# A change to a kernel

A Trainium2 kernel in Tile for eight cores. Each change is traced through the code before it is run; then its result is given, and at the end why.

## The inputs

From the reference program:

~~~python
kernel_name = 'mk_vit_tower_cls_d1_tok_img1024_r4_543267'
~~~

The reference program's inputs, by name, type and shape, before any split over the cores:

~~~text
x: bfloat16 [32, 3, 96, 96]
cls_tok: bfloat16 [1, 1, 256]
L0_tok_cls_token: bfloat16 [1, 1, 256]
L0_tok_cls_pos_embedding: bfloat16 [1, 1, 256]
L0_tok_ln1_g: bfloat16 [768]
L0_tok_ln1_b: bfloat16 [768]
L0_tok_W: bfloat16 [768, 256]
L0_tok_bias: bfloat16 [256]
L0_tok_ln2_g: bfloat16 [256]
L0_tok_ln2_b: bfloat16 [256]
L0_attn_W: bfloat16 [768, 256]
L0_attn_b: bfloat16 [768]
L0_ffn_centroids: bfloat16 [8, 256]
L0_ffn_ln_g: bfloat16 [8, 256]
L0_ffn_ln_b: bfloat16 [8, 256]
L0_ffn_w1: bfloat16 [8, 1024, 256]
L0_ffn_b1: bfloat16 [8, 1024]
L0_ffn_w2: bfloat16 [8, 256, 1024]
L0_ffn_b2: bfloat16 [8, 256]
~~~

## The kernel

This version passes the check below.

~~~python
import numpy as np
import ml_dtypes
from concourse import mybir
import concourse.bass as bass
BF = mybir.dt.bfloat16
F32 = mybir.dt.float32
FR = mybir.dt.float32r
F16 = mybir.dt.float16
OP = mybir.AluOpType
ACTF = mybir.ActivationFunctionType
AX = mybir.AxisListType
G8 = [list(range(8))]
CORES = ("core_a", "core_b", "hbm")
EPS = 1e-5
CAP = 48
NB = CAP // 16
T = 38
def input_shard_spec():
    return {
        "x": (CORES, None, None, None),
        "L0_ffn_ln_g": (CORES, None),
        "L0_ffn_ln_b": (CORES, None),
        "L0_ffn_w1": (CORES, None, None),
        "L0_ffn_b1": (CORES, None),
        "L0_ffn_w2": (CORES, None, None),
        "L0_ffn_b2": (CORES, None),
    }
def _consts():
    pos = np.arange(36)
    hy, wx = pos // 6, pos % 6
    omega = (1.0 / np.float32(10000.0) ** (np.arange(64, dtype=np.float32) / np.float32(63))).astype(np.float32)
    xx = wx[:, None].astype(np.float32) * omega[None]
    yy = hy[:, None].astype(np.float32) * omega[None]
    pe36 = np.concatenate([np.sin(xx), np.cos(xx), np.sin(yy), np.cos(yy)], 1)
    pe = np.zeros((128, 256), np.float32)
    t_of = np.arange(128) % 64
    i_of = np.arange(128) // 64
    valid = t_of < T
    for i in range(2):
        pe[64 * i + 2:64 * i + 38] = pe36
    nd = np.zeros((2, 128), np.float32)
    for b in range(2):
        nd[b] = valid & ((t_of >= 2) | ((b == 0) & (i_of == 0)))
    dup = lambda b, p: t_of[p] < 2 and not (b == 0 and i_of[p] == 0)
    L = np.zeros((3, 128, 128), np.float32)
    for li, (bs, bd) in enumerate(((0, 0), (0, 1), (1, 1))):
        for p in range(128):
            if not valid[p]:
                continue
            if dup(bd, p):
                if t_of[p] == 1 and bs == 0:
                    L[li, 0, p] = 1.0
                continue
            for q in range(128):
                if nd[bs, q] and (bs < bd or q < p):
                    L[li, q, p] = 1.0
    mask = np.zeros((128, T), np.float32)
    maskt = np.zeros((128, T), np.float32)
    delta = np.zeros((128, T), np.float32)
    s_of = np.arange(T)
    for p in range(128):
        t = t_of[p]
        if t < T:
            mask[p] = np.where(s_of > t, -1e30, 0.0)
            maskt[p] = np.where(t > s_of, -1e30, 0.0)
            delta[p, t] = 1.0
    bones = (i_of[:, None] == i_of[None, :]).astype(np.float32)
    ind = np.zeros((128, 384), np.float32)
    patch = (t_of >= 2) & valid
    ind[0, 0:128] = 1.0
    ind[1, 128:256] = patch
    ind[2, 256:384] = patch
    ind[3, 256:384] = t_of == 0
    ind[4, 256:384] = t_of == 1
    ind[5, 256:384] = t_of == 1
    pe_hi = pe.astype(ml_dtypes.bfloat16).astype(np.float32)
    pe_lo = pe - pe_hi
    row0 = np.zeros((128, 256), np.float32)
    row0[0, 0:128] = 1.0
    row0[0, 128:256] = ~valid
    e256 = np.tile(256.0 * np.arange(8), (128, 1))
    cb = np.concatenate([np.eye(128), ind, pe_hi, pe_lo, row0, mask, maskt, delta, bones, L[0], L[1], L[2], nd[0][:, None], nd[1][:, None], e256], 1)
    kmask = np.zeros((128, 4), np.float32)
    for p in range(128):
        kmask[p, (p % 64) // 16] = 1.0
    cf = np.concatenate([kmask, (nd.T - 1.0) * 1e4, np.tile(8.0 - np.arange(8), (128, 1)), np.eye(128)], 1)
    io = np.tile((256 * np.arange(8)[:, None] + np.arange(CAP)[None]).reshape(-1), (128, 1))
    return cb.astype(ml_dtypes.bfloat16), cf.astype(np.float32), io.astype(np.float16)
def kernel(tc, ins, outs):
    nc = tc.nc
    ET = mybir.EngineType
    with tc.sbuf_pool(name="sb", bufs=1) as pool, tc.psum_pool(name="ps", bufs=8) as pp:
        with tc.manual_schedule(engines={ET.PE, ET.DVE, ET.Activation}):
            _body(tc, nc, ins, outs, pool, pp)
def _body(tc, nc, ins, outs, pool, pp):
    ins = {k: v[(slice(None),) * len(v.shape)] for k, v in ins.items()}
    out = outs[0][:, :, :]
    cb_np, cf_np, io_np = _consts()
    cb_d = nc.inline_tensor(cb_np, name="cbf")
    cf_d = nc.inline_tensor(cf_np, name="cf32")
    io_d = nc.inline_tensor(io_np, name="cio")
    V, S, P, PE, Y = nc.vector, nc.scalar, nc.gpsimd, nc.tensor, nc.sync
    R2 = range(2)
    def sb(shape, dt, name):
        return pool.tile(shape, dt, name=name)
    def ps1(shape, dt, name):
        return pp.tile(shape, dt, name=name, tag="g")
    xt = sb([72, 16, 96], BF, "xt")
    xw = sb([72, 6, 16, 16], BF, "xw")
    idb = sb([128, 128], BF, "idb")
    W = sb([128, 2, 3, 256], BF, "W")
    NCB = cb_np.shape[1]
    cb = sb([128, NCB - 128], BF, "cb")
    cf = sb([128, cf_np.shape[1]], F32, "cf")
    io = sb([128, 8 * CAP], F16, "io")
    wq = sb([128, 6, 256], BF, "wq")
    w1 = sb([128, 8, 256], BF, "w1")
    w2 = sb([128, 2, 1024], BF, "w2")
    gb1 = sb([128, 2, 2, 3], BF, "gb1")
    vec = sb([6, 256], BF, "vec")
    rows = sb([128, 1024], BF, "rows")
    cen = sb([8, 256], BF, "cen")
    fgb = sb([128, 2, 2], BF, "fgb")
    fb1 = sb([128, 8], BF, "fb1")
    zb = sb([128, 128], BF, "zb")
    onesr = sb([128, 128], FR, "onesr")
    xT = sb([128, 6, 4, 64], FR, "xT")
    xsq = sb([128, 6, 4, 64], FR, "xsq")
    gW = sb([128, 6, 258], FR, "gW")
    V.memset(zb[:], 0.0)
    V.memset(rows[:], 0.0)
    S.dma_start(out=idb[:], in_=cb_d[:, 0:128])
    Y.dma_start(out=xt[:], in_=ins["x"].rearrange("b c (h p) w -> (b c h) p w", p=16))
    S.dma_start(out=gb1[:, 0], in_=ins["L0_tok_ln1_g"].rearrange("(a q c) -> q a c", a=2, c=3))
    Y.dma_start(out=W[:], in_=ins["L0_tok_W"].rearrange("(a q c) d -> q a c d", a=2, c=3))
    S.dma_start(out=gb1[:, 1], in_=ins["L0_tok_ln1_b"].rearrange("(a q c) -> q a c", a=2, c=3))
    S.preload_act_table_set("natural_log_exp_and_others")
    Y.dma_start(out=cb[:], in_=cb_d[:, 128:NCB])
    for j, (nm_, ap) in enumerate((("L0_tok_bias", None), ("L0_tok_ln2_g", None), ("L0_tok_ln2_b", None), ("cls_tok", 0), ("L0_tok_cls_token", 0), ("L0_tok_cls_pos_embedding", 0))):
        P.dma_start(out=vec[j:j + 1], in_=ins[nm_].unsqueeze(0) if ap is None else ins[nm_][0])
    Y.dma_start(out=wq[:], in_=ins["L0_attn_W"].rearrange("(n p) c -> p n c", p=128))
    Y.dma_start(out=rows[0:1, 0:768], in_=ins["L0_attn_b"].unsqueeze(0))
    Y.dma_start(out=cf[:], in_=cf_d[:, :])
    Y.dma_start(out=fgb[:, 0, :], in_=ins["L0_ffn_ln_g"][0].rearrange("(n p) -> p n", p=128))
    Y.dma_start(out=fgb[:, 1, :], in_=ins["L0_ffn_ln_b"][0].rearrange("(n p) -> p n", p=128))
    Y.dma_start(out=w1[:], in_=ins["L0_ffn_w1"][0].rearrange("(n p) d -> p n d", p=128))
    Y.dma_start(out=cen[:], in_=ins["L0_ffn_centroids"])
    Y.dma_start(out=w2[:], in_=ins["L0_ffn_w2"][0].rearrange("(n p) f -> p n f", p=128))
    Y.dma_start(out=io[:], in_=io_d[:, :])
    Y.dma_start(out=fb1[:], in_=ins["L0_ffn_b1"][0].rearrange("(n p) -> p n", p=128))
    Y.dma_start(out=rows[0:1, 768:1024], in_=ins["L0_ffn_b2"])
    o = 0
    def cut(n):
        nonlocal o
        o += n
        return cb[:, o - n:o]
    ind = cut(384)[0:6]
    peh, pel = cut(256), cut(256)
    e0 = cut(128)
    inv0 = cut(128)
    mask, maskt, delta = cut(T), cut(T), cut(T)
    bones = cut(128)
    Lm = [cut(128) for _ in range(3)]
    ndc = [cut(1), cut(1)]
    e256 = cut(8)
    kmask = cf[:, 0:4]
    ndb = cf[:, 4:6]
    e8 = cf[:, 6:14]
    idf = cf[:, 14:142]
    xTp = xT[:].rearrange("p c b t -> p (c b) t")
    xsp = xsq[:].rearrange("p c b t -> p (c b) t")
    V.memset(xTp[:, :, 0:2].bitcast(F32), 0.0)
    V.memset(xTp[:, :, 38:64].bitcast(F32), 0.0)
    V.memset(xsp[:, :, 0:2].bitcast(F32), 0.0)
    V.memset(onesr[:].bitcast(F32), 1.0)
    V.memset(gW[:, :, 256:258].bitcast(F32), 1.0)
    epst = sb([128, 2], F32, "epst")
    V.memset(epst[:, 0:1], EPS)
    V.memset(epst[:, 1:2], EPS * EPS)
    P.memset(xsp[:, :, 38:64].bitcast(F32), 0.0)
    Vt = [sb([128, 16, 17], BF, f"Vt{b}") for b in R2]
    pat = sb([128, 16, 17], BF, "pat")
    P.memset(pat[:], 0.0)
    P.memset(pat[0:1, :, 16:17], 1.0)
    for b in R2:
        P.memset(Vt[b][:, :, 16:17], 1.0)
    wi = [0]
    def warm(n):
        d = ps1([128, 128], F32, f"warm{wi[0]}")
        wi[0] += 1
        for _ in range(n):
            PE.matmul(d[:], lhsT=zb[:], rhs=zb[:], start=True, stop=True)
    warm(26)
    xps = [ps1([128, 3, 4, 36], F32, f"xps{a}") for a in range(2)]
    xtv = xt[:].rearrange("q p (w z) -> q w p z", w=6)
    V.tensor_copy(xw[:, 0:3], xtv[:, 0:3])
    V.tensor_copy(xw[:, 3:6], xtv[:, 3:6])
    g1f = sb([128, 6], F32, "g1f")
    S.copy(g1f[:], gb1[:, 0].rearrange("p a c -> p (a c)"))
    Wv = W[:].rearrange("p a c d -> p (a c) d")
    b1f = gb1[:, 1].rearrange("p a c -> p (a c)")
    for a in range(2):
        for w in range(6):
            PE.matmul(xps[a][:, :, :, w::6].rearrange("p c b h -> p b c h"), lhsT=xw[:, w, a * 8:a * 8 + 8].rearrange("q p z -> q (p z)"),
                      rhs=idb[0:72, 0:72], start=True, stop=True)
    def gwv(k):
        V.tensor_scalar(gW[:, k, 0:256], Wv[:, k], g1f[:, k:k + 1], None, OP.mult)
    def gws(k):
        S.activation(gW[:, k, 0:256], Wv[:, k], ACTF.Copy, scale=g1f[:, k:k + 1])
    def xte(k):
        V.tensor_copy(xT[:, 3 * k:3 * k + 3, :, 2:38], xps[k][:])
    def xse(k):
        S.activation(xsq[:, 3 * k:3 * k + 3, :, 2:38], xps[k][:], ACTF.Square)
    gwv(0), gwv(1), xte(0), gwv(2), xte(1)
    gws(3), gws(4), gws(5), xse(0), xse(1)
    ccp = ps1([128, 256], F32, "ccp")
    cbP = ccp[:]
    for k in range(6):
        PE.matmul(cbP, lhsT=b1f[:, k:k + 1].broadcast_to([128, 128]), rhs=Wv[:, k], start=(k == 0), stop=False)
    def rsq(dst, var, eps=None, scale=1.0, bias=0.0):
        S.activation(dst, var, ACTF.Ln, bias=epst[:, 0:1] if eps is None else eps, scale=scale)
        S.activation(dst, dst, ACTF.Exp, scale=-0.5, bias=bias)
    def each(shape, dt, name):
        return [sb(shape, dt, f"{name}{b}") for b in R2]
    F = [128, 256]
    C1 = [128, 1]
    nm, msq, var, r1, r2, ra = (each(C1, F32, n) for n in ("nm", "msq", "var", "r1", "r2", "ra"))
    u, z, wg, h, att, h1 = (each(F, F32, n) for n in ("u", "z", "wg", "h", "att", "hh"))
    st = [[sb([128, 6], F32, f"st{s}{b}") for b in R2] for s in range(3)]
    mv = [[sb([128, 2], F32, f"mv{s}{b}") for b in R2] for s in range(2)]
    xs0 = each(F, BF, "xs0")
    xsT = each([128, 2, 128], BF, "xsT")
    q = each([128, 2, 128], BF, "q")
    km = each([128, 4, 2, 128], BF, "km")
    yps, xp, qp, kp, vp = {}, {}, {}, {}, {}
    qps = ps1([128, 2, 2], F32, "qps")
    def xTb(t, k, b):
        return t[:, k, 2 * b:2 * b + 2].rearrange("p i t -> p (i t)")
    def pe_y(b):
        yps[b] = ps1([128, 258], F32, f"yps{b}")
        for k in range(6):
            PE.matmul(yps[b][:], lhsT=xTb(xT, k, b), rhs=gW[:, k], start=(k == 0), stop=(k == 5))
    def pe_q(b):
        for k in range(6):
            PE.matmul(qps[:, b], lhsT=xTb(xsq, k, b), rhs=onesr[:, 0:2], start=(k == 0), stop=(k == 5))
    csp = ps1([128, 256], F32, "csp")
    for k in range(6):
        PE.matmul(csp[:], lhsT=onesr[:], rhs=gW[:, k, 0:256], start=(k == 0), stop=(k == 5))
    csb = sb([128, 256], F32, "csb")
    S.copy(csb[:], csp[:])
    pe_y(0)
    pe_q(0)
    PE.matmul(cbP, lhsT=ind[:, 0:128], rhs=vec[:], start=False, stop=True)
    pe_y(1)
    pe_q(1)
    gbp = ps1([128, 2, 256], F32, "gbp")
    PE.matmul(gbp[:, 0], lhsT=ind[:, 128:256], rhs=vec[:], start=True, stop=True)
    PE.matmul(gbp[:, 1], lhsT=ind[:, 256:384], rhs=vec[:], start=True, stop=False)
    PE.matmul(gbp[:, 1], lhsT=idb[:], rhs=peh, start=False, stop=False)
    PE.matmul(gbp[:, 1], lhsT=idb[:], rhs=pel, start=False, stop=True)
    WT = sb([128, 2, 768], BF, "WT")
    wps = []
    for c in R2:
        wps.append(ps1([128, 768], BF, f"wps{c}"))
        for n in range(6):
            PE.transpose(wps[c][:, n * 128:(n + 1) * 128], wq[:, n, c * 128:(c + 1) * 128], idb[:])
    drep = sb([128, T, 8], BF, "drep")
    P.tensor_copy(drep[:], delta.unsqueeze(2).broadcast_to([128, T, 8]))
    fgf = sb([128, 2], F32, "fgf")
    P.tensor_copy(fgf[:], fgb[:, 0])
    fb1f = sb([128, 8], F32, "fb1f")
    w1u = sb([128, 2, 1024], BF, "w1u")
    w1T = sb([128, 2, 1024], BF, "w1T")
    w2T = sb([128, 8, 256], BF, "w2T")
    wp1, wp2 = {}, {}
    def pe_w1(c):
        wp1[c] = ps1([128, 1024], BF, f"w1p{c}")
        for n in range(8):
            PE.transpose(wp1[c][:, n * 128:(n + 1) * 128], w1[:, n, c * 128:(c + 1) * 128], idb[:])
    def pe_w2(hh):
        wp2[hh] = ps1([128, 4, 256], BF, f"w2p{hh}")
        for n in range(4):
            for c in range(2):
                PE.transpose(wp2[hh][:, n, c * 128:(c + 1) * 128], w2[:, c, (hh * 4 + n) * 128:(hh * 4 + n + 1) * 128], idb[:])
    def v_ln1(b):
        V.tensor_scalar(nm[b][:], yps[b][:, 256:257], -1.0 / 768, None, OP.mult)
        V.tensor_tensor(msq[b][:], nm[b][:], nm[b][:], OP.mult)
        V.scalar_tensor_tensor(var[b][:], qps[:, b, 0:1], 1.0 / 768, msq[b][:], OP.mult, OP.subtract)
        V.tensor_scalar(var[b][:], var[b][:], 0.0, None, OP.max)
    def v_u(b):
        V.scalar_tensor_tensor(u[b][:], csb[:], nm[b][:], yps[b][:, 0:256], OP.mult, OP.add)
    def v_z(b):
        V.scalar_tensor_tensor(z[b][:], u[b][:], r1[b][:], cbP, OP.mult, OP.add)
    def v_bn(s, b, t):
        V.bn_stats(st[s][b][:], t)
        V.bn_aggr(mv[s][b][:], st[s][b][:])
    def v_w(b):
        V.scalar_tensor_tensor(wg[b][:], z[b][:], mv[0][b][:, 0:1], gbp[:, 0], OP.subtract, OP.mult)
    def v_h(b):
        V.scalar_tensor_tensor(h[b][:], wg[b][:], r2[b][:], gbp[:, 1], OP.mult, OP.add)
    def v_xs0(b):
        V.tensor_scalar(xs0[b][:], h[b][:], mv[1][b][:, 0:1], ra[b][:], OP.subtract, OP.mult)
    v_ln1(0)
    v_u(0)
    rsq(r1[0][:], var[0][:])
    v_z(0)
    v_ln1(1)
    v_bn(0, 0, z[0][:])
    rsq(r1[1][:], var[1][:])
    v_u(1)
    rsq(r2[0][:], mv[0][0][:, 1:2])
    S.copy(WT[:, 0], wps[0][:])
    v_z(1)
    v_w(0)
    v_h(0)
    v_bn(0, 1, z[1][:])
    rsq(r2[1][:], mv[0][1][:, 1:2])
    v_bn(1, 0, h[0][:])
    rsq(ra[0][:], mv[1][0][:, 1:2])
    S.copy(WT[:, 1], wps[1][:])
    v_w(1)
    v_h(1)
    v_xs0(0)
    v_bn(1, 1, h[1][:])
    rsq(ra[1][:], mv[1][1][:, 1:2])
    v_xs0(1)
    def pe_xp(b):
        xp[b] = ps1([128, 2, 128], BF, f"xp{b}")
        for c in range(2):
            PE.transpose(xp[b][:, c], xs0[b][:, c * 128:(c + 1) * 128], idb[:])
        S.copy(xsT[b][:], xp[b][:])
    def pe_qkv(b):
        kp[b] = ps1([128, 2, 128], F32, f"kp{b}")
        qp[b] = ps1([128, 2, 128], F32, f"qp{b}")
        for n in (2, 3, 0, 1):
            dst = (qp if n < 2 else kp)[b][:, n % 2]
            PE.matmul(dst, lhsT=rows[:, n * 128:(n + 1) * 128], rhs=e0, start=True, stop=False)
            for c in range(2):
                PE.matmul(dst, lhsT=WT[:, c, n * 128:(n + 1) * 128], rhs=xsT[b][:, c], start=False, stop=(c == 1))
        vp[b] = ps1([128, 256], F32, f"vp{b}")
        PE.matmul(vp[b][:], lhsT=e0, rhs=rows[:, 512:768], start=True, stop=False)
        for c in range(2):
            PE.matmul(vp[b][:], lhsT=xsT[b][:, c], rhs=WT[:, c, 512:768], start=False, stop=(c == 1))
        S.activation(km[b][:, 0], kp[b][:], ACTF.Copy, scale=kmask[:, 0:1])
        V.tensor_scalar(km[b][:, 2], kp[b][:], kmask[:, 2:3], None, OP.mult)
        S.activation(km[b][:, 1], kp[b][:], ACTF.Copy, scale=kmask[:, 1:2])
        V.tensor_scalar(km[b][:, 3], kp[b][:], kmask[:, 3:4], None, OP.mult)
        S.copy(q[b][:], qp[b][:])
        S.copy(Vt[b][:, :, 0:16], vp[b][:].rearrange("p (h d) -> p h d", d=16))
    def sc_w1(c):
        P.tensor_scalar(w1T[:, c], w1u[:, c], fgf[:, c:c + 1], None, OP.mult)
    pe_w1(0)
    pe_xp(0)
    pe_qkv(0)
    pe_xp(1)
    pe_qkv(1)
    S.copy(w1u[:, 0], wp1[0][:])
    sc_w1(0)
    mrep = mask.unsqueeze(1).broadcast_to([128, 8, T])
    mtrep = maskt.unsqueeze(1).broadcast_to([128, 8, T])
    sps, stp, negm, Dm, PT = {}, {}, {}, {}, {}
    def pe_S(b, r):
        rs = slice(64 * r, 64 * r + 64)
        t = sps[b, r] = ps1([128, 304], F32, f"sps{b}{r}")
        PE.matmul(t[:], lhsT=idb[:], rhs=mrep, start=True, stop=False, skip_group_check=True)
        for hf in range(2):
            for i in range(2):
                os_ = slice(64 * i, 64 * i + 64)
                PE.matmul(t[os_, hf * 152:hf * 152 + 152], lhsT=q[b][rs, hf, os_], rhs=km[b][rs, :, hf, 64 * i:64 * i + T],
                          start=False, stop=(hf == 1), skip_group_check=True)
    def v_D(b, r):
        negm[b, r] = sb([128, 8], BF, f"negm{b}{r}")
        V.tensor_reduce(negm[b, r][:], sps[b, r][:].rearrange("p (a s) -> p a s", s=T), AX.X, OP.max, negate=True)
        Dm[b, r] = sb([128, T, 8], BF, f"D{b}{r}")
        V.tensor_tensor(Dm[b, r][:], drep[:], negm[b, r][:].unsqueeze(1).broadcast_to([128, T, 8]), OP.mult)
    def pe_ST(b, r):
        rs = slice(64 * r, 64 * r + 64)
        t = stp[b, r] = ps1([128, 304], F32, f"stp{b}{r}")
        PE.matmul(t[:], lhsT=idb[:], rhs=mtrep, start=True, stop=False, skip_group_check=True)
        for hf in range(2):
            for i in range(2):
                os_ = slice(64 * i, 64 * i + 64)
                for v in range(4):
                    PE.matmul(t[os_, hf * 152 + v * T:hf * 152 + (v + 1) * T], lhsT=km[b][rs, v, hf, os_], rhs=q[b][rs, hf, 64 * i:64 * i + T],
                              start=False, stop=False, skip_group_check=True)
    def pe_D(b, r):
        t = stp[b, r]
        PE.matmul(t[:], lhsT=bones, rhs=Dm[b, r][:].rearrange("p t a -> p a t"), start=False, stop=True, skip_group_check=True)
        PT[b, r] = sb([128, 8, T], BF, f"PT{b}{r}")
        S.activation(PT[b, r][:].rearrange("p a t -> p (a t)"), t[:], ACTF.Exp, scale=0.25)
    ops = {}
    def pe_AV(b):
        op = ops[b] = ps1([128, 272], F32, f"op{b}")
        PE.matmul(op[:], lhsT=inv0, rhs=pat[:].rearrange("p h d -> p (h d)"), start=True, stop=False, skip_group_check=True)
        for r in range(2):
            for i in range(2):
                ks = slice(64 * i, 64 * i + T)
                for rem in range(8):
                    hf, v = divmod(rem, 4)
                    hd = hf * 8 + r * 4 + v
                    PE.matmul(op[ks, hd * 17:hd * 17 + 17], lhsT=PT[b, r][ks, rem], rhs=Vt[b][ks, hd], start=False, stop=True, skip_group_check=True)
    rc = each([128, 16], F32, "rc")
    def v_att(b):
        oi = ops[b][:].rearrange("p (h d) -> p h d", d=17)
        V.reciprocal(rc[b][:], oi[:, :, 16])
        V.tensor_tensor(att[b][:].rearrange("p (h d) -> p h d", d=16), oi[:, :, 0:16], rc[b][:].unsqueeze(2).broadcast_to([128, 16, 16]), OP.mult)
        V.tensor_tensor(h1[b][:], h[b][:], att[b][:], OP.add)
    cenm = sb([8, 1], F32, "cenm")
    cenc = sb([8, 256], F32, "cenc")
    cT = sb([128, 2, 8], F32, "cT")
    def cent():
        V.tensor_reduce(cenm[:], cen[:], AX.X, OP.add)
        V.tensor_scalar(cenm[:], cenm[:], 1.0 / 256, None, OP.mult)
        V.tensor_scalar(cenc[:], cen[:], cenm[:], None, OP.subtract)
        cTp = ps1([128, 2, 8], F32, "cTp")
        for c in range(2):
            PE.transpose(cTp[:, c], cenc[:, c * 128:(c + 1) * 128], idf[0:8, 0:8])
        S.copy(cT[:], cTp[:])
    pe_S(0, 0)
    v_D(0, 0)
    pe_S(0, 1)
    pe_ST(0, 0)
    v_D(0, 1)
    pe_D(0, 0)
    pe_w1(1)
    S.copy(w1u[:, 1], wp1[1][:])
    sc_w1(1)
    pe_ST(0, 1)
    pe_S(1, 0)
    pe_D(0, 1)
    v_D(1, 0)
    pe_S(1, 1)
    pe_ST(1, 0)
    v_D(1, 1)
    pe_AV(0)
    pe_D(1, 0)
    pe_ST(1, 1)
    pe_D(1, 1)
    v_att(0)
    cent()
    pe_AV(1)
    mx = sb([128, 2], F32, "mx")
    lv = sb([128, 2, 2], F32, "lv")
    s2 = sb([128, 2], F32, "s2")
    slot = sb([128, 2], F32, "slot")
    hT = each([128, 2, 128], F32, "hT")
    ge = each([128, 8], F32, "ge")
    t1 = each([128, 8], F32, "tt")
    m2 = each(C1, F32, "mm")
    ns2 = each(C1, F32, "ns2")
    oh = each([128, 8], BF, "oh")
    Pm = each([128, 8 * CAP], BF, "Pm")
    xn = each(F, BF, "xn")
    base = each(F, F32, "base")
    hp, rawp, posp = {}, {}, {}
    def pe_hT(b):
        hp[b] = ps1([128, 2, 128], F32, f"hp{b}")
        for c in range(2):
            PE.transpose(hp[b][:, c], h1[b][:, c * 128:(c + 1) * 128], idf)
        S.copy(hT[b][:], hp[b][:])
    def pe_raw(b):
        rawp[b] = ps1([128, 8], F32, f"rawp{b}")
        for c in range(2):
            PE.matmul(rawp[b][:], lhsT=hT[b][:, c], rhs=cT[:, c], start=(c == 0), stop=(c == 1))
    def v_bn3(b):
        V.bn_stats(st[2][b][:], h1[b][:])
        V.bn_aggr(lv[:, b], st[2][b][:])
    def v_oh(b):
        V.tensor_reduce(mx[:, b:b + 1], rawp[b][:], AX.X, OP.max)
        V.scalar_tensor_tensor(ge[b][:], rawp[b][:], mx[:, b:b + 1], e8, OP.is_ge, OP.mult)
        V.tensor_reduce(m2[b][:], ge[b][:], AX.X, OP.max)
        V.tensor_scalar(oh[b][:], ge[b][:], m2[b][:], None, OP.is_equal)
    def pe_pos(b):
        posp[b] = ps1([128, 8], F32, f"posp{b}")
        PE.matmul(posp[b][:], lhsT=idb[:], rhs=e256, start=True, stop=False)
        if b == 1:
            PE.matmul(posp[b][:], lhsT=Lm[1], rhs=oh[0][:], start=False, stop=False)
        PE.matmul(posp[b][:], lhsT=Lm[2 * b], rhs=oh[b][:], start=False, stop=True)
    def v_slot(b):
        V.tensor_tensor_reduce(out=t1[b][:], in0=oh[b][:], in1=posp[b][:], scale=1.0, scalar=0.0, op0=OP.mult, op1=OP.add, accum_out=slot[:, b:b + 1])
        V.tensor_scalar(Pm[b][:], io[:], slot[:, b:b + 1], None, OP.is_equal)
    def s_rs2(b):
        rsq(s2[:, b:b + 1], lv[:, b, 1:2], eps=epst[:, 1:2], scale=1.0 + EPS, bias=ndb[:, b:b + 1])
    def v_ns2(b):
        V.scalar_tensor_tensor(ns2[b][:], lv[:, b, 0:1], -1.0, s2[:, b:b + 1], OP.mult, OP.mult)
    def s_xn(b):
        S.activation(xn[b][:], h1[b][:], ACTF.Identity, scale=s2[:, b:b + 1], bias=ns2[b][:])
    pe_hT(0)
    v_bn3(0)
    pe_raw(0)
    v_oh(0)
    s_rs2(0)
    v_att(1)
    pe_hT(1)
    v_ns2(0)
    v_bn3(1)
    pe_raw(1)
    pe_pos(0)
    s_xn(0)
    s_rs2(1)
    v_oh(1)
    v_ns2(1)
    pe_pos(1)
    s_xn(1)
    v_slot(0)
    v_slot(1)
    pe_w2(0)
    S.copy(w2T[:, 0:4], wp2[0][:])
    pe_w2(1)
    S.copy(w2T[:, 4:8], wp2[1][:])
    FW = 2 * CAP + 2
    send = sb([128, 8, FW], BF, "send")
    recv = sb([128, 8, FW], BF, "recv")
    ysend = sb([128, NB, 256], BF, "ysend")
    yr = sb([128, NB, 256], BF, "yr")
    fin = each([128, 8, 256], BF, "fin")
    mine = each(F, BF, "mine")
    with tc.collective(replica_groups=G8, shared_outs=[recv[:], yr[:], fin[0][:], fin[1][:]], sems=4) as cc:
        sems = cc.sems
        cntp = ps1([128, 8], F32, "cntp")
        PE.matmul(cntp[:], lhsT=ndc[0].broadcast_to([128, 128]), rhs=oh[0][:], start=True, stop=False)
        PE.matmul(cntp[:], lhsT=ndc[1].broadcast_to([128, 128]), rhs=oh[1][:], start=False, stop=True)
        cmx = sb([128, 1], F32, "cmx")
        V.tensor_reduce(cmx[:], cntp[:], AX.X, OP.max)
        V.tensor_copy(send[:, :, 2 * CAP:FW], cmx[:].unsqueeze(2).broadcast_to([128, 8, 2]))
        for c in range(2):
            dp = ps1([128, 8 * CAP], F32, f"dp{c}")
            for b in range(2):
                PE.matmul(dp[:], lhsT=xn[b][:, c * 128:(c + 1) * 128], rhs=Pm[b][:], start=(b == 0), stop=(b == 1))
            dst = send[:, :, c * CAP:(c + 1) * CAP]
            src = dp[:].rearrange("p (e j) -> p e j", j=CAP)
            if c == 0:
                V.tensor_copy(dst, src)
            else:
                S.copy(dst, src)
        n = cc.remote_dma_broadcast_einops(recv[:], send[:], remote_sem=sems[0], rearrange="R p S f -> S p R f")
        cc.wait_inc(sems[0], n, acquire=[recv[:]])
        b1p = ps1([128, 8], F32, "b1p")
        for f in range(8):
            for c in range(2):
                PE.matmul(b1p[:, f:f + 1], lhsT=w1u[:, c, f * 128:(f + 1) * 128], rhs=fgb[:, 1, c:c + 1], start=(c == 0), stop=(c == 1))
        V.tensor_tensor(fb1f[:], b1p[:], fb1[:], OP.add)
        r3 = sb([128, 2], F32, "r3")
        rsq(r3[:], lv[:, :, 1])
        alpha = sb([128, 2], F32, "alpha")
        V.tensor_tensor(alpha[:], mx[:], r3[:], OP.mult)
        V.tensor_scalar(alpha[:], alpha[:], -80.0, None, OP.max)
        S.activation(alpha[:], alpha[:], ACTF.Exp, scale=-1.0)
        nr3 = sb([128, 2], F32, "nr3")
        V.scalar_tensor_tensor(nr3[:], lv[:, :, 0], -1.0, r3[:], OP.mult, OP.mult)
        V.tensor_scalar(r3[:], r3[:], 1.0, None, OP.add)
        V.tensor_scalar(alpha[:], alpha[:], 1.0, None, OP.add)
        V.reciprocal(alpha[:], alpha[:])
        ptp = ps1([128, 2, NB, 128], BF, "ptp")
        for b in R2:
            for k in range(NB):
                PE.transpose(ptp[:, b, k], Pm[b][:].rearrange("p (q k) -> p k q", k=NB)[:, k], idb[:])
        PmT = sb([128, 2, NB, 128], BF, "PmT")
        V.tensor_copy(PmT[:], ptp[:])
        hid = sb([128, 8, 8, CAP], BF, "hid")
        yp = {}
        def pe_w1f(f):
            fp = ps1([128, 8 * CAP], F32, f"fp{f}")
            for c in range(2):
                PE.matmul(fp[:], lhsT=w1T[:, c, f * 128:(f + 1) * 128], rhs=recv[:, :, c * CAP:(c + 1) * CAP], start=(c == 0), stop=(c == 1))
            hv = hid[:, f].rearrange("p r j -> p (r j)")
            if f % 2 == 0:
                V.tensor_scalar(hv, fp[:], fb1f[:, f:f + 1], 0.0, OP.add, OP.max)
            else:
                S.activation(hv, fp[:], ACTF.Relu, bias=fb1f[:, f:f + 1])
        def pe_y2(k, f):
            if f == 0:
                yp[k] = ps1([128, 256], F32, f"yp{k}")
                PE.matmul(yp[k][:], lhsT=e0, rhs=rows[:, 768:1024], start=True, stop=False)
            PE.matmul(yp[k][:], lhsT=hid[:, f].rearrange("p r j -> p (r j)").rearrange("p (q k) -> p k q", k=NB)[:, k], rhs=w2T[:, f], start=False, stop=(f == 7))
        for f in range(8):
            pe_w1f(f)
            if f >= 3:
                pe_y2(0, f - 3)
        for b in R2:
            S.activation(base[b][:], h1[b][:], ACTF.Identity, scale=r3[:, b:b + 1], bias=nr3[:, b:b + 1])
        for f in range(6):
            pe_y2(1, f)
        for f in range(5, 8):
            pe_y2(0, f)
        V.tensor_copy(ysend[:, 0], yp[0][:])
        for f in range(6, 8):
            pe_y2(1, f)
        S.copy(ysend[:, 1], yp[1][:])
        for f in range(8):
            pe_y2(2, f)
        V.tensor_copy(ysend[:, 2], yp[2][:])
        n = cc.remote_dma_broadcast_einops(yr[:], ysend[:], remote_sem=sems[1], rearrange="R (S a) k d -> S (R a) k d")
        cc.wait_inc(sems[1], n, acquire=[yr[:]])
        ov_ = out.rearrange("(r b i) t d -> b i t r d", i=2, b=2)
        ns = []
        for b in R2:
            fo = ps1([128, 256], F32, f"fo{b}")
            for k in range(NB):
                PE.matmul(fo[:], lhsT=PmT[:, b, k], rhs=yr[:, k], start=(k == 0), stop=(k == NB - 1))
            V.scalar_tensor_tensor(mine[b][:], fo[:], alpha[:, b:b + 1], base[b][:], OP.mult, OP.add)
            ns.append(cc.remote_dma_broadcast_einops(fin[b][:], mine[b][:], remote_sem=sems[2 + b], repeat="R p f -> S p R f"))
        for b in R2:
            cc.wait_inc(sems[2 + b], ns[b], acquire=[fin[b][:]])
            for i in R2:
                Y.dma_start(out=ov_[b, i], in_=fin[b][64 * i:64 * i + T])
~~~

## The check

Each version is built for the chip and then run in the instruction-level simulator with its race detector on. The run must end, and the outputs must be finite and agree with the reference within bounds. A version can fail by a data race, a semaphore race, a deadlock, NaN or inf, wrong values, a read of memory that it has not written, or a refusal by the build. The simulator fills memory that was never written with NaN and refuses most reads of bytes that still belong to an earlier tile. Tile gives a tile its slot at its first write; tiles of one tag take their slots in the order in which the code first writes them, while other ready work may be reordered; a deadlock over slots is found when the kernel is built.

## Change 1, to the kernel above

~~~diff
--- before.py
+++ after.py
@@ -129,9 +129,9 @@
     gW = sb([128, 6, 258], FR, "gW")
     V.memset(zb[:], 0.0)
     V.memset(rows[:], 0.0)
-    S.dma_start(out=idb[:], in_=cb_d[:, 0:128])
     Y.dma_start(out=xt[:], in_=ins["x"].rearrange("b c (h p) w -> (b c h) p w", p=16))
     S.dma_start(out=gb1[:, 0], in_=ins["L0_tok_ln1_g"].rearrange("(a q c) -> q a c", a=2, c=3))
+    S.dma_start(out=idb[:], in_=cb_d[:, 0:128])
     Y.dma_start(out=W[:], in_=ins["L0_tok_W"].rearrange("(a q c) d -> q a c d", a=2, c=3))
     S.dma_start(out=gb1[:, 1], in_=ins["L0_tok_ln1_b"].rearrange("(a q c) -> q a c", a=2, c=3))
     S.preload_act_table_set("natural_log_exp_and_others")
@@ -185,11 +185,14 @@
     for b in R2:
         P.memset(Vt[b][:, :, 16:17], 1.0)
     wi = [0]
-    def warm(n):
-        d = ps1([128, 128], F32, f"warm{wi[0]}")
+    def warm(n, on=None):
+        src = zb[:] if on is None else on
+        d = ps1([128, src.shape[1]], F32, f"warm{wi[0]}")
         wi[0] += 1
         for _ in range(n):
-            PE.matmul(d[:], lhsT=zb[:], rhs=zb[:], start=True, stop=True)
+            PE.matmul(d[:], lhsT=zb[:], rhs=src, start=True, stop=True)
+    def bits(t):
+        return t[:].bitcast(BF)
     warm(26)
     xps = [ps1([128, 3, 4, 36], F32, f"xps{a}") for a in range(2)]
     xtv = xt[:].rearrange("q p (w z) -> q w p z", w=6)
@@ -203,6 +206,7 @@
         for w in range(6):
             PE.matmul(xps[a][:, :, :, w::6].rearrange("p c b h -> p b c h"), lhsT=xw[:, w, a * 8:a * 8 + 8].rearrange("q p z -> q (p z)"),
                       rhs=idb[0:72, 0:72], start=True, stop=True)
+        warm(4)
     def gwv(k):
         V.tensor_scalar(gW[:, k, 0:256], Wv[:, k], g1f[:, k:k + 1], None, OP.mult)
     def gws(k):
@@ -213,10 +217,6 @@
         S.activation(xsq[:, 3 * k:3 * k + 3, :, 2:38], xps[k][:], ACTF.Square)
     gwv(0), gwv(1), xte(0), gwv(2), xte(1)
     gws(3), gws(4), gws(5), xse(0), xse(1)
-    ccp = ps1([128, 256], F32, "ccp")
-    cbP = ccp[:]
-    for k in range(6):
-        PE.matmul(cbP, lhsT=b1f[:, k:k + 1].broadcast_to([128, 128]), rhs=Wv[:, k], start=(k == 0), stop=False)
     def rsq(dst, var, eps=None, scale=1.0, bias=0.0):
         S.activation(dst, var, ACTF.Ln, bias=epst[:, 0:1] if eps is None else eps, scale=scale)
         S.activation(dst, dst, ACTF.Exp, scale=-0.5, bias=bias)
@@ -225,6 +225,7 @@
     F = [128, 256]
     C1 = [128, 1]
     nm, msq, var, r1, r2, ra = (each(C1, F32, n) for n in ("nm", "msq", "var", "r1", "r2", "ra"))
+    epm = each(C1, F32, "epm")
     u, z, wg, h, att, h1 = (each(F, F32, n) for n in ("u", "z", "wg", "h", "att", "hh"))
     st = [[sb([128, 6], F32, f"st{s}{b}") for b in R2] for s in range(3)]
     mv = [[sb([128, 2], F32, f"mv{s}{b}") for b in R2] for s in range(2)]
@@ -233,7 +234,7 @@
     q = each([128, 2, 128], BF, "q")
     km = each([128, 4, 2, 128], BF, "km")
     yps, xp, qp, kp, vp = {}, {}, {}, {}, {}
-    qps = ps1([128, 2, 2], F32, "qps")
+    qps = {}
     def xTb(t, k, b):
         return t[:, k, 2 * b:2 * b + 2].rearrange("p i t -> p (i t)")
     def pe_y(b):
@@ -241,15 +242,19 @@
         for k in range(6):
             PE.matmul(yps[b][:], lhsT=xTb(xT, k, b), rhs=gW[:, k], start=(k == 0), stop=(k == 5))
     def pe_q(b):
+        qps[b] = ps1([128, 2], F32, f"qps{b}")
         for k in range(6):
-            PE.matmul(qps[:, b], lhsT=xTb(xsq, k, b), rhs=onesr[:, 0:2], start=(k == 0), stop=(k == 5))
+            PE.matmul(qps[b][:], lhsT=xTb(xsq, k, b), rhs=onesr[:, 0:2], start=(k == 0), stop=(k == 5))
+    pe_y(0)
+    pe_q(0)
     csp = ps1([128, 256], F32, "csp")
     for k in range(6):
         PE.matmul(csp[:], lhsT=onesr[:], rhs=gW[:, k, 0:256], start=(k == 0), stop=(k == 5))
     csb = sb([128, 256], F32, "csb")
-    S.copy(csb[:], csp[:])
-    pe_y(0)
-    pe_q(0)
+    ccp = ps1([128, 256], F32, "ccp")
+    cbP = ccp[:]
+    for k in range(6):
+        PE.matmul(cbP, lhsT=b1f[:, k:k + 1].broadcast_to([128, 128]), rhs=Wv[:, k], start=(k == 0), stop=False)
     PE.matmul(cbP, lhsT=ind[:, 0:128], rhs=vec[:], start=False, stop=True)
     pe_y(1)
     pe_q(1)
@@ -283,10 +288,12 @@
             for c in range(2):
                 PE.transpose(wp2[hh][:, n, c * 128:(c + 1) * 128], w2[:, c, (hh * 4 + n) * 128:(hh * 4 + n + 1) * 128], idb[:])
     def v_ln1(b):
+        S.activation(msq[b][:], yps[b][:, 256:257], ACTF.Square, scale=1.0 / 768)
         V.tensor_scalar(nm[b][:], yps[b][:, 256:257], -1.0 / 768, None, OP.mult)
-        V.tensor_tensor(msq[b][:], nm[b][:], nm[b][:], OP.mult)
-        V.scalar_tensor_tensor(var[b][:], qps[:, b, 0:1], 1.0 / 768, msq[b][:], OP.mult, OP.subtract)
-        V.tensor_scalar(var[b][:], var[b][:], 0.0, None, OP.max)
+        V.scalar_tensor_tensor(var[b][:], qps[b][:, 0:1], 1.0 / 768, msq[b][:], OP.mult, OP.max)
+        V.tensor_scalar(epm[b][:], msq[b][:], -1.0, EPS, OP.mult, OP.add)
+    def r_ln1(b):
+        rsq(r1[b][:], var[b][:], eps=epm[b][:])
     def v_u(b):
         V.scalar_tensor_tensor(u[b][:], csb[:], nm[b][:], yps[b][:, 0:256], OP.mult, OP.add)
     def v_z(b):
@@ -301,34 +308,48 @@
     def v_xs0(b):
         V.tensor_scalar(xs0[b][:], h[b][:], mv[1][b][:, 0:1], ra[b][:], OP.subtract, OP.mult)
     v_ln1(0)
+    r_ln1(0)
+    S.copy(csb[:], csp[:])
     v_u(0)
-    rsq(r1[0][:], var[0][:])
+    v_ln1(1)
     v_z(0)
-    v_ln1(1)
+    r_ln1(1)
+    warm(3, bits(u[0]))
     v_bn(0, 0, z[0][:])
-    rsq(r1[1][:], var[1][:])
     v_u(1)
+    warm(3, bits(z[0]))
     rsq(r2[0][:], mv[0][0][:, 1:2])
     S.copy(WT[:, 0], wps[0][:])
     v_z(1)
+    warm(3, bits(u[1]))
     v_w(0)
+    warm(3, bits(z[1]))
+    v_bn(0, 1, z[1][:])
     v_h(0)
-    v_bn(0, 1, z[1][:])
+    warm(3, bits(wg[0]))
     rsq(r2[1][:], mv[0][1][:, 1:2])
     v_bn(1, 0, h[0][:])
+    warm(3, bits(h[0]))
     rsq(ra[0][:], mv[1][0][:, 1:2])
     S.copy(WT[:, 1], wps[1][:])
     v_w(1)
     v_h(1)
     v_xs0(0)
+    warm(2, bits(wg[1]))
     v_bn(1, 1, h[1][:])
     rsq(ra[1][:], mv[1][1][:, 1:2])
     v_xs0(1)
+    cenm = sb([8, 1], F32, "cenm")
+    cenc = sb([8, 256], F32, "cenc")
+    cT = sb([128, 2, 8], F32, "cT")
+    V.tensor_reduce(cenm[:], cen[:], AX.X, OP.add)
+    V.tensor_scalar(cenm[:], cenm[:], 1.0 / 256, None, OP.mult)
+    V.tensor_scalar(cenc[:], cen[:], cenm[:], None, OP.subtract)
     def pe_xp(b):
         xp[b] = ps1([128, 2, 128], BF, f"xp{b}")
         for c in range(2):
             PE.transpose(xp[b][:, c], xs0[b][:, c * 128:(c + 1) * 128], idb[:])
-        S.copy(xsT[b][:], xp[b][:])
+        (S.copy if b == 0 else V.tensor_copy)(xsT[b][:], xp[b][:])
     def pe_qkv(b):
         kp[b] = ps1([128, 2, 128], F32, f"kp{b}")
         qp[b] = ps1([128, 2, 128], F32, f"qp{b}")
@@ -349,12 +370,15 @@
         S.copy(Vt[b][:, :, 0:16], vp[b][:].rearrange("p (h d) -> p h d", d=16))
     def sc_w1(c):
         P.tensor_scalar(w1T[:, c], w1u[:, c], fgf[:, c:c + 1], None, OP.mult)
+    def s_w1(c, hh):
+        S.copy(w1u[:, c, 512 * hh:512 * hh + 512], wp1[c][:, 512 * hh:512 * hh + 512])
+    pe_xp(0)
     pe_w1(0)
-    pe_xp(0)
     pe_qkv(0)
     pe_xp(1)
     pe_qkv(1)
-    S.copy(w1u[:, 0], wp1[0][:])
+    s_w1(0, 0)
+    s_w1(0, 1)
     sc_w1(0)
     mrep = mask.unsqueeze(1).broadcast_to([128, 8, T])
     mtrep = maskt.unsqueeze(1).broadcast_to([128, 8, T])
@@ -405,13 +429,7 @@
         V.reciprocal(rc[b][:], oi[:, :, 16])
         V.tensor_tensor(att[b][:].rearrange("p (h d) -> p h d", d=16), oi[:, :, 0:16], rc[b][:].unsqueeze(2).broadcast_to([128, 16, 16]), OP.mult)
         V.tensor_tensor(h1[b][:], h[b][:], att[b][:], OP.add)
-    cenm = sb([8, 1], F32, "cenm")
-    cenc = sb([8, 256], F32, "cenc")
-    cT = sb([128, 2, 8], F32, "cT")
     def cent():
-        V.tensor_reduce(cenm[:], cen[:], AX.X, OP.add)
-        V.tensor_scalar(cenm[:], cenm[:], 1.0 / 256, None, OP.mult)
-        V.tensor_scalar(cenc[:], cen[:], cenm[:], None, OP.subtract)
         cTp = ps1([128, 2, 8], F32, "cTp")
         for c in range(2):
             PE.transpose(cTp[:, c], cenc[:, c * 128:(c + 1) * 128], idf[0:8, 0:8])
@@ -423,11 +441,12 @@
     v_D(0, 1)
     pe_D(0, 0)
     pe_w1(1)
-    S.copy(w1u[:, 1], wp1[1][:])
+    s_w1(1, 0)
+    pe_ST(0, 1)
+    pe_D(0, 1)
+    s_w1(1, 1)
     sc_w1(1)
-    pe_ST(0, 1)
     pe_S(1, 0)
-    pe_D(0, 1)
     v_D(1, 0)
     pe_S(1, 1)
     pe_ST(1, 0)
@@ -436,9 +455,8 @@
     pe_D(1, 0)
     pe_ST(1, 1)
     pe_D(1, 1)
+    cent()
     v_att(0)
-    cent()
-    pe_AV(1)
     mx = sb([128, 2], F32, "mx")
     lv = sb([128, 2, 2], F32, "lv")
     s2 = sb([128, 2], F32, "s2")
@@ -485,29 +503,36 @@
         V.scalar_tensor_tensor(ns2[b][:], lv[:, b, 0:1], -1.0, s2[:, b:b + 1], OP.mult, OP.mult)
     def s_xn(b):
         S.activation(xn[b][:], h1[b][:], ACTF.Identity, scale=s2[:, b:b + 1], bias=ns2[b][:])
+    dp = {}
+    def pe_dp(b):
+        for c in range(2):
+            if b == 0:
+                dp[c] = ps1([128, 8 * CAP], F32, f"dp{c}")
+            PE.matmul(dp[c][:], lhsT=xn[b][:, c * 128:(c + 1) * 128], rhs=Pm[b][:], start=(b == 0), stop=(b == 1))
     pe_hT(0)
+    pe_AV(1)
+    pe_raw(0)
     v_bn3(0)
-    pe_raw(0)
+    s_rs2(0)
     v_oh(0)
-    s_rs2(0)
     v_att(1)
+    pe_pos(0)
+    warm(3, bits(att[1]))
     pe_hT(1)
     v_ns2(0)
+    s_xn(0)
+    warm(1, bits(h1[1]))
+    pe_raw(1)
+    v_slot(0)
     v_bn3(1)
-    pe_raw(1)
-    pe_pos(0)
-    s_xn(0)
     s_rs2(1)
+    pe_dp(0)
     v_oh(1)
     v_ns2(1)
     pe_pos(1)
     s_xn(1)
-    v_slot(0)
     v_slot(1)
-    pe_w2(0)
-    S.copy(w2T[:, 0:4], wp2[0][:])
-    pe_w2(1)
-    S.copy(w2T[:, 4:8], wp2[1][:])
+    pe_dp(1)
     FW = 2 * CAP + 2
     send = sb([128, 8, FW], BF, "send")
     recv = sb([128, 8, FW], BF, "recv")
@@ -524,17 +549,18 @@
         V.tensor_reduce(cmx[:], cntp[:], AX.X, OP.max)
         V.tensor_copy(send[:, :, 2 * CAP:FW], cmx[:].unsqueeze(2).broadcast_to([128, 8, 2]))
         for c in range(2):
-            dp = ps1([128, 8 * CAP], F32, f"dp{c}")
-            for b in range(2):
-                PE.matmul(dp[:], lhsT=xn[b][:, c * 128:(c + 1) * 128], rhs=Pm[b][:], start=(b == 0), stop=(b == 1))
             dst = send[:, :, c * CAP:(c + 1) * CAP]
-            src = dp[:].rearrange("p (e j) -> p e j", j=CAP)
+            src = dp[c][:].rearrange("p (e j) -> p e j", j=CAP)
             if c == 0:
                 V.tensor_copy(dst, src)
             else:
                 S.copy(dst, src)
         n = cc.remote_dma_broadcast_einops(recv[:], send[:], remote_sem=sems[0], rearrange="R p S f -> S p R f")
         cc.wait_inc(sems[0], n, acquire=[recv[:]])
+        pe_w2(0)
+        S.copy(w2T[:, 0:4], wp2[0][:])
+        pe_w2(1)
+        S.copy(w2T[:, 4:8], wp2[1][:])
         b1p = ps1([128, 8], F32, "b1p")
         for f in range(8):
             for c in range(2):
@@ -557,6 +583,7 @@
                 PE.transpose(ptp[:, b, k], Pm[b][:].rearrange("p (q k) -> p k q", k=NB)[:, k], idb[:])
         PmT = sb([128, 2, NB, 128], BF, "PmT")
         V.tensor_copy(PmT[:], ptp[:])
+        warm(8)
         hid = sb([128, 8, 8, CAP], BF, "hid")
         yp = {}
         def pe_w1f(f):
~~~

### Trace

1. The hunks in order.
- The `idb` load moves behind the `gb1[:, 0]` load on the ACT queue.
- `warm(n, on)` takes another moving operand. Its tile is `[128, src.shape[1]]` F32 under tag "g". `bits(t)` views an F32 tile as BF.
- `warm(4)` runs after each `xps` half.
- `ccp` moves behind `csp`. `epm` is new, and `qps` becomes two tiles.
- `pe_y(0)` and `pe_q(0)` come before `csp`, and the `csb` copy is issued later.
- `v_ln1` is rewritten. `r_ln1` and seven warms on u, z, wg and h are new.
- The centroid arithmetic on DVE comes earlier. `xsT[1]` is copied by DVE. The `w1u` copies are halved.
- `cent`, `pe_AV(1)`, `v_slot(0)` and `pe_pos(0)` are reordered. `pe_dp` is split and leaves the collective block.
- `pe_w2` moves behind the first `wait_inc`, and `warm(8)` follows `ptp`.

2. Is the new warm operand legal? `[128,256]` F32 viewed as BF is `[128,512]`. The result `d` is 512 × 4 = 2048 bytes, exactly one bank, and a moving operand of 512 columns is the limit. Both operands are bf16 in SBUF with K = 128. `zb[:]` itself still gives 128 columns, 512 bytes. These shapes fit.

3. Are the viewed bytes written first?
- `warm(3, bits(u[0]))` follows `v_u(0)`, and the one on `z[0]` follows `v_z(0)`.
- u[1] follows `v_u(1)`, and z[1] follows `v_z(1)`.
- wg[0], h[0] and wg[1] each follow their `v_w` or `v_h`.
- att[1] and h1[1] follow `v_att(1)`.

Each producer covers 128 × 256. `u` is made from full `csb` and `yps[:, 0:256]`; `att` is made from all 16 heads of `op`. None of these tiles is written again, so no later write races with the read.

4. Can the warm products harm anything? The low half of an F32 read as bf16 can have an all-ones exponent, and 0 times such a value is NaN in `d`. No instruction reads `d`. The next tile in that bank starts with `start=True` or a transpose. The Trainium skill says a `first_mm` matmul overwrites its outputs and clears the bank's bits over its quadrants. The partly built tiles also need a look: `sps`, `stp` and `op` are first covered whole by the `idb` or `inv0` matmul; `posp` and `dp` are covered whole too. No NaN can flow to an output. Whether the check objects to a NaN in an unread PSUM tile is not settled by the printed lines, so this remains a risk.

5. Slots, early part. `xps0` and `xps1` are freed by `xte` and `xse`; `pe_q(0)` needs `xsq`, so both are free once it has run. Then yps0, qps0, csp, ccp, yps1, qps1, gbp and wps0 fill eight. wps1 is the ninth. It needs one release, for example qps0 at `V.scalar_tensor_tensor(var[b][:], qps[b][:, 0:1], ...)`. That needs the ACT Square on yps0 and nothing later on PE. csp is freed by `S.copy(csb[:], csp[:])`, which follows only `r_ln1(0)` on ACT. warm(u[0]) is the tenth tile, and its data already demands `v_u(0)`, which frees yps0. No cycle forms here.

6. Do the three in-order engines block each other there?
- DVE: ln1(0), u0, ln1(1), z0, bn z0, u1, z1, w0, bn z1, h0, bn h0, w1, h1, xs0(0), bn h1, xs0(1).
- ACT: square 0, r1[0], csb, square 1, r1[1], r2[0], WT0, r2[1], ra0, WT1, ra1.
- PE: everything through wps1, then warms on u0, z0, u1, z1, wg0, h0, wg1.

`v_h(0)` needs r2[0], which needs bn z0, earlier on DVE. WT0 and WT1 need transposes issued before any of the new warms on data. Each wait points backwards.

7. Numbers in `v_ln1`. Square with scale 1/768 gives mean². `var` = max(q/768, msq), and `epm` = EPS − msq. Ln then takes var + epm = max(q/768 − msq, 0) + EPS, up to rounding. The skill gives the affine as one fused multiply-add, so only `epm` and the inputs are rounded beforehand. Padding rows have msq = 0 and q = 0, which gives EPS and a finite Ln. The previous form was max(q/768 − msq, 0) + EPS, so the values agree. `epm` is a written `[128,1]` F32 bias in SBUF. `nm` is still written before `v_u`.

8. `csp` and `ccp`. The `cbP` group now runs k = 0..5 and the `ind` matmul closes it with `stop=True`. `v_z` reads `cbP` at call time, after its definition. `csb` is written before `v_u(0)` in the code.

9. QKV and attention slots. xp0 is freed by `xsT[0]`. w1p0, kp0, qp0, vp0, xp1, kp1, qp1 and vp1 make eight, and kp0 is freed without any later PE work. DVE does `km[0]` and then `xsT[1]`, before `km[1]`, so the qkv(1) matmuls find their operand. ACT then runs the two w1u halves, exp00, half (1,0), exp01, half (1,1), exp10 and exp11. w1p1 is held across exp01. That needs only stp01 and `pe_D(0,1)`, with few tiles live. `sc_w1(1)` follows both halves, which cover 0..511 and 512..1023.

10. Centroids. `cenc` is written before `cent()` transposes it. `cT` is copied on ACT before hT0, and `pe_raw(0)` comes after both.

11. Routing order.
- PE: hT0, AV1, raw0, pos0, warm att1, hT1, warm h1, raw1, dp(0), pos1, dp(1), cntp.
- DVE: att0, bn3(0), oh0, att1, ns2(0), slot0, bn3(1), oh1, ns2(1), slot1.
- ACT: hT0, s2[0], hT1, xn0, s2[1], xn1.

(The hT copies sit inside `pe_hT`.) slot0 needs pos0, which needs oh0, which needs raw0. dp(0) needs xn0 and Pm[0]. xn0 stands behind the hT1 copy, which PE supplies earlier. s2[1] needs bn3(1), behind slot0. No cycle appears. Of the `oh` tiles `posp[0]` uses only `oh[0]`, so slot0 may precede oh1.

12. `dp[0]` and `dp[1]` stay open together, with `start` at b = 0 and `stop` at b = 1. Each holds 384 × 4 = 1536 bytes in its own bank, so neither start clears the other's bits. The pos1 matmuls between them use another bank. The two are read into `send` after dp(1). Live tiles at cntp are about four.

13. Inside the collective, `w2T` is written before `pe_y2` reads it, and `b1p` reads the complete `w1u`. The `wait_inc` counts and the four sems are untouched. w2p0 and w2p1 are copied by ACT in order. `warm(8)` reads only `zb`.

14. Weighing. Order, slots, coverage and arithmetic all close. The riskiest new access is the bf16 view of F32 data in the warms. `d` is read by nobody and each later tile begins with an overwriting matmul or transpose, which closes it for the outputs; a check on intermediate NaN is what could overturn this. The forecast is a pass, with E as the main alternative.

Verdict before the run: it passes the check (chance of passing: 72 in 100).

### Result

The version produced NaN or inf.

~~~text
concourse.bass_interp.WorkerFailure: Worker process crashed during simulation: 1 (exit code 1), 2 (exit code 1), 3 (exit code 1), 4 (exit code 1), 5 (exit code 1), 6 (exit code 1), 7 (exit code 1), 8 (exit code 1)
Worker 1 raised bass_rust.NonfiniteError: u0_244 has 77 nan elements, 0.11749267578125%
(The other workers' errors are in this exception's `raised`, and on stderr.)
~~~

## Trying a fix

Worker 1's message names `u0_244`, the tile `u[0]`, with 77 NaN elements, 0.1175%. That share makes a total of 65536 = 128 × 512, so the count is over the bf16 view from `bits(u[0])`, not over the 128 × 256 floats. Each F32 becomes two bf16 elements, and its low half is mantissa bits that can form an all-ones exponent. The padding and class rows of `u[0]` are zero, leaving 72 × 256 = 18432 low halves; one in 256 gives 72, near 77. `warm(3, bits(u[0]))` reads them as `rhs` and the run stops on the operand. Step 4 saw the pattern but cleared it because `d` is unread. The repair can supply finite bf16 values that still depend on the producer. Mending `bits` serves every data warm: z, wg, h, att and h1 carry the same slip.

~~~diff
--- before.py
+++ after.py
@@ -193,5 +193,5 @@
             PE.matmul(d[:], lhsT=zb[:], rhs=src, start=True, stop=True)
     def bits(t):
-        return t[:].bitcast(BF)
+        return t[:].bitcast(BF).rearrange("p (n k) -> p k n", k=2)[:, 1]
     warm(26)
     xps = [ps1([128, 3, 4, 36], F32, f"xps{a}") for a in range(2)]
~~~

The odd bf16 elements are the high halves of the floats: sign, exponent and top mantissa bits, finite whenever the F32 is finite. The view has 256 columns, so `d` takes 1024 bytes and fits its bank, and each warm still waits for its tile. The rearrange and index follow the form used on `Pm`. Risks are a check that looks at the skipped bytes too, and a later fault this early stop hid. Slots and arithmetic recount clean, so a pass is likely. Chance of passing: 86 in 100.

The patched version passed the check.

The run confirms that the high-half view gets past the value check at all nine data warms, since one edit of `bits` serves them all; it was not run on a chip. The patch cures the fault: the operands themselves are finite, and each warm still waits for its tile. The try says that step 4 cleared the pattern; step 4 cleared it for the outputs only and kept the check on an unread tile as a risk. The patch gives up half of each data warm's moving columns, 256 in place of 512. An F32 warm with an F32 zero `lhsT` would be another place, untested.

## Why change 1 failed

The deciding rule is that the check lists "NaN or inf" as a failure without limiting it to the outputs, and the simulator applied it to a matmul operand. A finite F32 tile viewed as bf16 need not stay finite in its low halves. Before the change `warm` read `zb` alone, which is memset to zero, so no warm met such a value.

On a chip (not run) only the checker objects: the skill says a `first_mm` matmul and a 1- or 2-byte transpose overwrite PSUM, and the later tiles begin with a starting matmul or a transpose.

The trace in hindsight. Step 4 asked only whether NaN in `d` could reach an output, and left open whether the check minds "a NaN in an unread PSUM tile". The non-finite value already stands in the operand, one step before PSUM. The check names "NaN or inf" as a failure in its own right, beside the demand that the outputs be finite, so `d` being unread closes nothing for the operand, which the matmul reads.

Counting the low halves, as the try did, would have made a non-finite element in the first data warm all but certain before the run.

Step 2 passed the view on its size and dtype without asking what its values are. Step 14 then ranked a nearly certain event as a mere alternative, with "closes it for the outputs". The lines that the slot, order and arithmetic steps cleared stand unchanged in the patched version, which passes.

To carry over. When a change feeds a bitcast of F32 data to an engine as bf16, count the non-finite patterns that the low halves can hold. A check on values along the way sees the operand even if the product is never read.
